# A change to a kernel

A Trainium2 kernel in raw Bass for eight cores. Each change is traced through the code before it is run; then its result is given, and at the end why.

## The inputs

From the reference program:

~~~python
kernel_name = 'mk_recurrent_d1_jaxref_2048_cbf732'
def setup_inputs(seed: int = 0):
    np.random.seed(seed)
    _w = jnp.asarray
    def _L0_attn_setup():
        import jax, jax.numpy as jnp
        import numpy as np
        D_MODEL = 2048
        NHEAD = 16
        LN_EPS = 1e-05
        key = jax.random.key(seed)
        ks = jax.random.split(key, 6)
        scale = 1.0 / np.sqrt(D_MODEL)
        return {'x': jax.random.normal(ks[0], (4, 4096, D_MODEL), dtype=jnp.float32), 'Wq': jax.random.normal(ks[1], (D_MODEL, D_MODEL), dtype=jnp.float32) * scale, 'Wv': jax.random.normal(ks[2], (D_MODEL, D_MODEL), dtype=jnp.float32) * scale, 'Wg': jax.random.normal(ks[3], (D_MODEL, D_MODEL), dtype=jnp.float32) * scale, 'Wo': jax.random.normal(ks[4], (D_MODEL, D_MODEL), dtype=jnp.float32) * scale, 'beta': jnp.full((NHEAD,), -0.2, dtype=jnp.float32), 'ln_g': jnp.ones((D_MODEL,), dtype=jnp.float32), 'ln_b': jnp.zeros((D_MODEL,), dtype=jnp.float32)}
    _L0_attn_in = _L0_attn_setup()
    def _L0_ffn_setup():
        import jax, jax.numpy as jnp
        import numpy as np
        DIM = 2048
        INNER = 4 * DIM
        EPS = 1e-05
        def simple_rms_norm(x):
            d = x.shape[-1]
            n = jnp.linalg.norm(x, axis=-1, keepdims=True)
            return x / jnp.maximum(n, 1e-12) * jnp.sqrt(jnp.asarray(d, x.dtype))
        def activation_quant(x):
            scale = 127.0 / jnp.clip(jnp.max(jnp.abs(x), axis=-1, keepdims=True), EPS)
            return jnp.clip(jnp.round(x * scale), -128, 127) / scale
        def weight_quant(w):
            scale = 1.0 / jnp.clip(jnp.mean(jnp.abs(w)), EPS)
            return jnp.clip(jnp.round(w * scale), -1, 1) / scale
        def ste(x, q):
            return x + jax.lax.stop_gradient(q - x)
        def bitlinear158(x, w):
            xn = simple_rms_norm(x)
            xq = ste(xn, activation_quant(xn))
            wq = ste(w, weight_quant(w))
            return jnp.einsum('bsi,oi->bso', xq, wq)
        key = jax.random.key(seed)
        k1, k2, k3 = jax.random.split(key, 3)
        x = jax.random.normal(k1, (4, 2048, DIM), dtype=jnp.float32)
        w1 = jax.random.normal(k2, (INNER, DIM), dtype=jnp.float32) * DIM ** (-0.5)
        w2 = jax.random.normal(k3, (DIM, INNER), dtype=jnp.float32) * INNER ** (-0.5)
        return {'x': x, 'w1': w1, 'w2': w2}
    _L0_ffn_in = _L0_ffn_setup()
    _d = {
        "L0_attn_x": _L0_attn_in["x"],
        "L0_attn_Wq": _L0_attn_in["Wq"],
        "L0_attn_Wv": _L0_attn_in["Wv"],
        "L0_attn_Wg": _L0_attn_in["Wg"],
        "L0_attn_Wo": _L0_attn_in["Wo"],
        "L0_attn_beta": _L0_attn_in["beta"],
        "L0_attn_ln_g": _L0_attn_in["ln_g"],
        "L0_attn_ln_b": _L0_attn_in["ln_b"],
        "L0_ffn_w1": _L0_ffn_in["w1"],
        "L0_ffn_w2": _L0_ffn_in["w2"],
    }
    _x0 = _d["L0_attn_x"]
    _d["L0_attn_x"] = jax.random.normal(jax.random.fold_in(jax.random.key(seed), 1), (2, 16384, 2048), dtype=_x0.dtype)
    del _x0
    return _d
~~~

## The kernel

This version passes the check below. Parts that the changes do not touch are left out, as marked.

~~~python
import numpy as np
import ml_dtypes
import concourse.bass as bass
import concourse.mybir as mybir
from concourse.bass_utils import run_bass_kernel_spmd
from contextlib import ExitStack
F32 = mybir.dt.float32
BF16 = mybir.dt.bfloat16
FP8 = mybir.dt.float8e4
I32 = mybir.dt.int32
AF = mybir.ActivationFunctionType
ALU = mybir.AluOpType
# ... lines 13 to 16 left out
TOK = 4096
# ... lines 18 to 21 left out
SQD = 45.254833995939045
# ... lines 23 to 29 stand in the diff
EARLY_AT = (0, 4, 10)
# ... lines 31 to 33 left out
        self.sem, self.n, self.table = sem, 0, table
    def up(self, *name, k=1):
        self.n += k
        if name:
            self.table[name] = self.n
        return k
    def mark(self, *name):
        self.table[name] = self.n
    def at(self, *name):
        return self.table.get(name, 1)
# ... lines 44 to 50 stand in the diff
    return [ABS_BASE[st] + g for g in share(ABS_SHARE[st], s)]
# ... lines 52 to 55 left out
    return [k for k in range(12, 25) if slot_step(k) == s]
# ... lines 57 to 62 stand in the diff
    return share(QUANT_SHARE[st], s)
def ring_attn(hf, st, c):
    return 64 * hf + 16 * st + c
# ... lines 66 to 83 left out
def quad_tile(qd, t):
    a, pz = divmod(qd, 2)
# ... lines 86 to 108 left out
def _program(nc, tables):
# ... lines 110 to 128 left out
    with ExitStack() as ctx:
        base = (nc.sbuf_base + 63) // 64 * 64
        spot = [0]
        def at(name, width, dtyp, off):
            return nc.alloc_sbuf_tensor_at(name, [128, width], dtyp, offset=base + off)
        OX, OY, ORING, OZ = 0, 65536, 131072, 147456
        OXT, OROW, OMACC, OBG, OQST, OP, OSM = 163840, 172032, 176128, 178176, 194560, 198656, 206848
        xn = at("xn", 32768, BF16, OX)
        y = at("y", 32768, BF16, OY)
        wr = [at(f"wr{i}", 2048, BF16, ORING + 4096 * i) for i in range(4)]
        sumy = at("sumy", 2048, F32, OZ)
        sumq = at("sumq", 2048, F32, OZ + 8192)
        xs = [at(f"xs{i}", 2048, F32, OZ + 8192 * i if i < 2 else OY + 8192 * (i - 2)) for i in range(4)]
        xt = [at(f"xt{i}", 512, F32, OXT + 2048 * i) for i in range(4)]
        xti = [at(f"xti{i}", 512, I32, OXT + 2048 * i) for i in range(4)]
        meanb = at("meanb", 512, F32, OROW)
        rsb = at("rsb", 512, F32, OROW + 2048)
        macc = [at("macc0", 512, F32, OMACC), at("macc1", 512, F32, OP + 4096)]
        bg = [at(f"bg{i}", 1024, F32, OBG + 4096 * i) for i in range(4)]
        bgi = [at(f"bgi{i}", 1024, I32, OBG + 4096 * i) for i in range(4)]
# ... lines 149 to 165 left out
        vt = [at(f"vt{i}", 512, F32, OX + 49152 + 2048 * i) for i in range(2)]
        sg = [at(f"sg{i}", 512, F32, OX + 53248 + 2048 * i) for i in range(2)]
        sin = [at(f"sin{i}", 512, BF16, OX + 57344 + 1024 * i) for i in range(4)]
# ... lines 169 to 175 left out
        sg4 = [at(f"sg4{i}", 512, F32, OX + 53248 + 2048 * i if i < 2 else OQST + 2048 * (i - 2)) for i in range(4)]
# ... lines 177 to 182 left out
        xres = [at(f"xres{i}", 512, F32, OP + 2048 * i) for i in range(4)]
# ... lines 184 to 218 left out
        BASE = [small(f"BASE{i}", 64, BF16) for i in range(2)]
        zsum = small("zsum", 8)
        cons = small("cons", 2)
        wcol = small("wcol", 8)
        fh = small("fh", 32)
        assert OSM + spot[0] <= 212800, spot[0]
        ps = [ctx.enter_context(nc.psum_tensor(f"ps{i}", [128, 512], F32)) for i in range(8)]
        def tally(name):
            return Tally(ctx.enter_context(nc.semaphore(name)), tables.setdefault(name, {}))
        T = tally("t_done")
        V = tally("v_done")
        S = tally("s_done")
# ... lines 231 to 234 left out
        P = tally("p_done")
        PF = [[tally(f"pref_loaded{h}{j}") for j in range(4)] for h in range(5)]
        BG = [tally(f"bg_loaded{i}") for i in range(4)]
# ... lines 238 to 241 left out
        XR = [tally(f"res_loaded{i}") for i in range(4)]
        SI = [tally(f"s_loaded{i}") for i in range(4)]
# ... lines 244 to 246 left out
        def xn_at(c, n):
            return xn[:, 2048 * c + 512 * n:2048 * c + 512 * n + 512]
        def y_at(c, n):
            return y[:, 2048 * c + 512 * n:2048 * c + 512 * n + 512]
        def tok(t, n):
            return t[:, 512 * n:512 * n + 512]
# ... lines 253 to 284 left out
        def sync(b):
            def load_x(n, m):
                i = 4 * n + m
                if n == 4 and m < 2:
                    b.wait_ge(V.sem, V.at("yg", 0, 63))
                elif i >= 4:
                    b.wait_ge(V.sem, V.at("xst", i - 4 if i < 6 else i - 2))
                r = 512 * n + 128 * m
                k = xs_at(i)
                b.dma_start(out=xs[k][:, :], in_=x_d[r:r + 128, :]).then_inc(XS[k].sem, XS[k].up("x", i, k=16))
# ... lines 295 to 309 stand in the diff
                if g < 4:
                    b.wait_ge(T.sem, T.at("pz", 22))
                elif g < 260:
# ... lines 313 to 315 left out
                b.dma_start(out=bg[g % 4][:, :], in_=bg_src(k)).then_inc(BG[g % 4].sem, BG[g % 4].up("bg", g, k=16))
# ... lines 317 to 337 left out
            for st in (GV, GG, GO):
                for s in range(64):
# ... lines 340 to 353 stand in the diff
                        load_pair(QUANT_BASE[st] + j)
                    if st == GO and s % 2 == 1:
# ... lines 356 to 359 left out
                b.wait_ge(T.sem, T.at("blk", r - 4))
# ... lines 361 to 393 left out
        def pool(b):
# ... lines 395 to 397 left out
                    b.wait_ge(T.sem, T.at("blk", r - 4))
                b.dma_start(out=wr[r % 4][:, :], in_=W_d[st][c]).then_inc(RG[r % 4].sem, RG[r % 4].up("w", r, k=16))
            def load_pref(g):
                old = home_before(g)
                if old >= 0:
                    b.wait_ge(T.sem, T.at("pz", old))
                elif PREF_HOME[g] == 4:
# ... lines 405 to 407 left out
                    b.dma_start(out=t[:, :], in_=xp_d[128 * i:128 * i + 128, :]).then_inc(sem.sem, sem.up("p", i, k=16))
# ... lines 409 to 415 stand in the diff
                if c == 0:
                    b.tensor_copy(tok(sumy, n), y_at(c, n)).then_inc(P.sem, P.up("sumy", hf, s))
                else:
                    b.wait_ge(P.sem, P.at("sumy", hf, s - 4))
                    b.tensor_tensor(tok(sumy, n), tok(sumy, n), y_at(c, n), ALU.add).then_inc(P.sem, P.up("sumy", hf, s))
# ... lines 421 to 424 left out
                    b.wait_ge(P.sem, P.at("sumq", hf, s - 4))
                b.tensor_tensor(tok(sumq, n), tok(sumq, n), sqt[s % 2][:, :], ALU.add).then_inc(P.sem, P.up("sumq", hf, s))
# ... lines 427 to 447 left out
            for k in range(16, 128):
                if k + 3 < 128:
                    load_w((k + 3) // 64, (k + 3) // 16 % 4, (k + 3) % 16)
                hf, st, c = k // 64, k // 16 % 4, k % 16
                if st == GV:
                    for s in range(4 * c, 4 * c + 4):
                        add_sum(hf, s)
# ... lines 455 to 460 stand in the diff
            for i in range(2):
                b.wait_ge(SS[i].sem, SS[i].at("s", 1, 14 + i))
            def load_xq(blk, c):
                i = 128 + 16 * blk + c
                b.wait_ge(V.sem, V.at("xqi", i - 4))
                b.wait_ge(S.sem, S.at("xq", i - 4))
                b.dma_start(out=xt[i % 4][:, :], in_=xT_d[blk, c]).then_inc(XP[i % 4].sem, XP[i % 4].up("xt", i, k=16))
# ... lines 468 to 478 left out
                        b.wait_ge(T.sem, T.at("up", 0, 63))
# ... lines 480 to 488 left out
            def load_units(blk, x):
                for j in range(4):
                    u = 4 * x + j
                    b.wait_ge(OS[j].sem, OS[j].n)
                    b.dma_start(out=two(xres[j][:, :]), in_=unit(xT_d, blk, u)).then_inc(XR[j].sem, XR[j].up("x", blk, u, k=16))
                    hi, th = QUADRANT[x]
                    oc, t0 = 8 * hi + 2 * j, 512 * (blk % 4) + 256 * th
                    b.dma_start(out=two(sin[j][:, :]), in_=s_d[blk // 4, oc:oc + 2, :, t0:t0 + 256].rearrange("o p t -> p o t")
# ... lines 497 to 508 stand in the diff
                b.dma_start(out=unit(out_d, blk, u), in_=two(xres[j][:, :])).then_inc(OS[j].sem, OS[j].up("o", blk, u, k=16))
# ... lines 510 to 518 left out
            for pz in range(4):
                for j in range(4):
                    oc = 4 * pz + j
                    if pz > 0:
                        b.wait_ge(OS[j].sem, OS[j].n)
                    b.dma_start(out=xres[j][:, :], in_=xT_d[0, oc]).then_inc(XR[j].sem, XR[j].up("x", 0, oc, k=16))
                    b.dma_start(out=sin[j][:, :], in_=s_d[0, oc, :, 0:512]).then_inc(SI[j].sem, SI[j].up("s", 0, oc, k=16))
                for qd in QUADS[pz]:
                    for i in range(5):
                        store_combo(qd, i)
# ... lines 529 to 535 stand in the diff
                    if blk == 1:
# ... lines 537 to 549 left out
        def vector(b):
            def own():
                b.wait_ge(V.sem, V.n)
# ... lines 553 to 555 left out
            def x_sub(n, m):
                i = 4 * n + m
                h = xs_at(i)
                b.wait_ge(XS[h].sem, XS[h].at("x", i))
                own()
                for k in range(4):
                    b.bn_stats(bst[:, 6 * k:6 * k + 6], xs[h][:, 512 * k:512 * k + 512]
                               ).then_inc(V.sem, V.up("xst", i))
                own()
                b.bn_aggr(mv[:, 2 * m:2 * m + 2], bst[:, :]).then_inc(V.sem, V.up())
                if m == 3:
                    own()
                    b.tensor_copy(MEAN[:, 4 * n:4 * n + 4], mv[:, 0:8:2]).then_inc(V.sem, V.up())
                    own()
                    b.tensor_copy(VAR[:, 4 * n:4 * n + 4], mv[:, 1:8:2]).then_inc(V.sem, V.up("xvar", n))
            def x_rows(n, banks):
                b.wait_ge(T.sem, T.at("bmean", n))
# ... lines 573 to 579 stand in the diff
            def x_max(n, c):
                i = 16 * n + c
# ... lines 582 to 587 stand in the diff
                    b.tensor_tensor(acc[:, :], acc[:, :], xsq[i % 2][:, :], ALU.max).then_inc(V.sem, V.up("xmax", i))
            def x_chunk(n, c):
                i = 16 * n + c
                t = xt[i % 4]
                b.wait_ge(XT[i % 4].sem, XT[i % 4].at("xt", i))
                own()
# ... lines 594 to 604 stand in the diff
                own()
                b.reciprocal(f[:, 16:24], f[:, 8:16]).then_inc(V.sem, V.up())
                own()
                b.scalar_tensor_tensor(f[:, 16:24], f[:, 0:8], 0.5, f[:, 16:24], ALU.mult, ALU.mult).then_inc(V.sem, V.up())
                own()
                b.scalar_tensor_tensor(f[:, 8:16], f[:, 8:16], 0.5, f[:, 16:24], ALU.mult, ALU.add).then_inc(V.sem, V.up())
            def x_final(n, bank):
                cc = slice(4 * n, 4 * n + 4)
                b.wait_ge(T.sem, T.at("mtr", n))
                own()
                b.reduce_max(fx[:, 0:4], ps[bank][:, :].rearrange("p (m f) -> p m f", m=4), AX.X
                             ).then_inc(V.sem, V.up("xmx", n))
                b.tensor_tensor(fx[:, 4:8], RS[:, cc], RS[:, cc], ALU.mult).then_inc(V.sem, V.up())
                own()
                b.scalar_tensor_tensor(fx[:, 4:8], VAR[:, cc], float(D), fx[:, 4:8], ALU.mult, ALU.mult
                                       ).then_inc(V.sem, V.up())
                own()
                b.tensor_scalar(fx[:, 0:8], fx[:, 0:8], 1e-34, None, ALU.max).then_inc(V.sem, V.up("xn2", n))
                b.wait_ge(S.sem, S.at("xnrm", n))
                refine(fx)
                own()
                b.tensor_scalar(fx[:, 12:16], fx[:, 12:16], 1e-12, None, ALU.max).then_inc(V.sem, V.up())
                own()
                b.reciprocal(fx[:, 16:20], fx[:, 12:16]).then_inc(V.sem, V.up())
                own()
                b.tensor_scalar(fx[:, 16:20], fx[:, 16:20], SQD, None, ALU.mult).then_inc(V.sem, V.up())
                own()
                b.tensor_tensor(fx[:, 20:24], fx[:, 8:12], RS[:, cc], ALU.mult).then_inc(V.sem, V.up())
                own()
                b.tensor_tensor(fx[:, 20:24], fx[:, 20:24], fx[:, 16:20], ALU.mult).then_inc(V.sem, V.up())
                own()
                b.tensor_scalar(fx[:, 20:24], fx[:, 20:24], 1e-5, None, ALU.max).then_inc(V.sem, V.up())
                own()
                b.reciprocal(fx[:, 0:4], fx[:, 20:24]).then_inc(V.sem, V.up())
                b.tensor_scalar(E1[:, cc], fx[:, 20:24], 1.0 / 127.0, None, ALU.mult).then_inc(V.sem, V.up())
                own()
                b.scalar_tensor_tensor(fx[:, 0:4], fx[:, 16:20], 127.0, fx[:, 0:4], ALU.mult, ALU.mult
                                       ).then_inc(V.sem, V.up())
                own()
                b.tensor_tensor(AQ[:, cc], fx[:, 0:4], RS[:, cc], ALU.mult).then_inc(V.sem, V.up("xfin", n))
# ... lines 645 to 697 left out
                b.wait_ge(X.sem, X.at("xt", i))
# ... lines 699 to 701 left out
                b.tensor_tensor(xti[i % 4][:, :], xt[i % 4][:, :], rsb[:, :], ALU.mult).then_inc(V.sem, V.up("xqi", i))
# ... lines 703 to 726 left out
            b.wait_ge(T.sem, T.at("pz", 23))
# ... lines 728 to 740 left out
# ... lines 741 to 753 stand in the diff
            def quant_share(st, s, n=64):
                for j in (quant_steps(st, s) if n == 64 else share(QUANT_SHARE[st], s, n)):
                    quant_pair(QUANT_BASE[st] + j)
            for hf in range(2):
                if hf == 1:
                    b.wait_ge(S.sem, S.at("abs", 255))
                    own()
                    b.reduce_sum(wcol[:, 0:1], absw[:, 0:128], AX.X).then_inc(V.sem, V.up())
                    b.reduce_sum(wcol[:, 1:2], absw[:, 128:256], AX.X).then_inc(V.sem, V.up("wtot"))
                    b.wait_ge(T.sem, T.at("wtot"))
                    own()
# ... lines 765 to 771 stand in the diff
                            own()
                            b.tensor_scalar(E1[:, :], E1[:, :], wcol[:, 2:3], None, ALU.mult).then_inc(V.sem, V.up("e1"))
                        quant_share(Q, s)
                for s, (c, n) in enumerate(steps(hf, GV)):
# ... lines 776 to 779 left out
                    b.wait_ge(T.sem, T.at("mm", hf, GV, s))
# ... lines 781 to 798 left out
                b.wait_ge(P.sem, P.at("sumq", hf, 63))
                for n in range(4):
                    own()
                    b.tensor_tensor(nrmt[n % 2][:, :], tok(sumy, n), tok(sumy, n), ALU.mult).then_inc(V.sem, V.up())
                    b.wait_ge(T.sem, T.at("ymsq", hf, n))
                    own()
                    b.scalar_tensor_tensor(tok(sumq, n), ps[4 + n][:, :], 1.0 / D, nrmt[n % 2][:, :],
# ... lines 806 to 812 stand in the diff
                    b.wait_ge(V.sem, V.at("nrm2", hf, s))
                    b.scalar_tensor_tensor(y_at(c1, n1), nrmt[s % 2][:, :], lnb[:, c1:c1 + 1], gate[s % 4][:, :],
                                           ALU.add, ALU.mult).then_inc(V.sem, V.up("yg", hf, s))
                for s, (c, n) in enumerate(steps(hf, GG)):
                    own()
                    b.tensor_tensor(nrmt[s % 2][:, :], y_at(c, n), tok(sumy, n), ALU.subtract
                                    ).then_inc(V.sem, V.up("nrm1", hf, s))
# ... lines 820 to 825 stand in the diff
                        quant_share(GG, s)
# ... lines 827 to 844 stand in the diff
# ... lines 845 to 847 left out
                        quant_share(GO, s)
# ... lines 849 to 852 left out
                b.wait_ge(T.sem, T.at("up", blk, ic))
# ... lines 854 to 859 left out
            def up_stats(blk, ic):
# ... lines 861 to 871 left out
                elif blk > 0:
                    b.tensor_tensor(hsum[p][:, :], hsum[p][:, :], hsq[i % 2][:, :], ALU.add
                                    ).then_inc(V.sem, V.up("acc", blk, ic))
# ... lines 875 to 900 stand in the diff
# ... lines 901 to 919 left out
            def t_ops(blk, p, k0, k1):
                (ha, ta, sign), (hb, tb) = (T_PAIR[p][0] + (T_PAIR[p][2],)), T_PAIR[p][1]
                for kc in range(k0, k1):
# ... lines 923 to 926 left out
                        b.wait_ge(T.sem, T.at("blk", ring_down(blk, 8 * p0 + 2 * a0 + 1)))
                    b.tensor_tensor(t_at(t), h_at(blk, 32 * ha + kc)[:, 256 * ta:256 * ta + 256],
                                    h_at(blk, 32 * hb + kc)[:, 256 * tb:256 * tb + 256],
                                    ALU.add if sign > 0 else ALU.subtract).then_inc(V.sem, V.up("t", blk, p, kc))
            def part(t, i):
                return t[:, 512 * i:512 * i + 512]
# ... lines 933 to 939 stand in the diff
                b.tensor_tensor(two(vt[u % 2][:, :]), two(vt[u % 2][:, :]), e2_half(QUADRANT[u // 4][1]), ALU.mult
# ... lines 941 to 1069 left out
        def scalar(b):
            def own():
                b.wait_ge(S.sem, S.n)
# ... lines 1073 to 1078 left out
            def x_rs(n):
                b.wait_ge(V.sem, V.at("xvar", n))
                own()
                b.activation(lnv[:, :], VAR[:, 4 * n:4 * n + 4], AF.Ln, bias=eps).then_inc(S.sem, S.up())
                own()
                b.activation(RS[:, 4 * n:4 * n + 4], lnv[:, :], AF.Exp, scale=-0.5).then_inc(S.sem, S.up("xrs", n))
            def x_nrm(n):
                b.wait_ge(V.sem, V.at("xn2", n))
                b.activation(fx[:, 8:16], fx[:, 0:8], AF.Sqrt).then_inc(S.sem, S.up("xnrm", n))
            def x_sq(n, c):
                i = 16 * n + c
                b.wait_ge(V.sem, V.at("xc", i))
                if i >= 2:
                    b.wait_ge(V.sem, V.at("xmax", i - 2))
                b.activation(xsq[i % 2][:, :], xt[i % 4][:, :], AF.Square).then_inc(S.sem, S.up("xsq", i))
# ... lines 1094 to 1108 left out
            def pref_base(g):
# ... lines 1110 to 1112 left out
                    b.wait_ge(T.sem, T.at("pz", g - 2))
                for jj in range(4):
                    b.activation(BASE[p][:, 16 * jj:16 * jj + 16], expc[p][:, 16 * jj:16 * jj + 16], AF.Exp,
                                 bias=pbias[p][:, jj:jj + 1]).then_inc(S.sem, S.up("base", g))
# ... lines 1117 to 1123 left out
            def evac(hf, st, s, c, n, bank):
                b.wait_ge(T.sem, T.at("mm", hf, st, s))
                if st == Q:
                    if hf == 1 and s == 0:
                        b.wait_ge(T.sem, T.at("mm", 0, GO, 63))
# ... lines 1129 to 1135 left out
                else:
# ... lines 1137 to 1140 left out
                    b.activation(sst[c % 2][:, 512 * n:512 * n + 512], ps[bank][:, :], AF.Copy
                                 ).then_inc(S.sem, S.up("ev", hf, st, s))
            def absmean(st, s):
                for g in abs_share(st, s):
# ... lines 1145 to 1150 stand in the diff
                for c in range(16):
                    x_sq(n, c)
# ... lines 1153 to 1184 left out
            def q_conv(blk, c):
                i = 128 + 16 * blk + c
                b.wait_ge(V.sem, V.at("xqi", i))
                if blk < 2 and c == 0:
                    b.wait_ge(T.sem, T.at("mm", 1, GG, 63))
                b.activation(xq[blk % 2][:, 512 * c:512 * c + 512], xti[i % 4][:, :], AF.Copy
                             ).then_inc(S.sem, S.up("xq", i))
            for hf in range(2):
                if hf == 1:
                    for s, (c, n) in enumerate(steps(1, Q)):
# ... lines 1195 to 1200 stand in the diff
                        b.wait_ge(P.sem, P.at("sumq", hf, s - 2))
                    if hf == 1 and s < 2:
                        b.wait_ge(SS[1].sem, SS[1].at("s", 0, 15))
                    if c == 0:
                        b.activation(tok(sumq, n), y_at(c, n), AF.Square).then_inc(S.sem, S.up("ysq", hf, s))
                    else:
# ... lines 1207 to 1237 stand in the diff
                i = 64 * blk + ic
# ... lines 1239 to 1255 left out
                    square(blk, ic)
# ... lines 1257 to 1262 stand in the diff
                                q_conv(blk + 1, k)
# ... lines 1264 to 1289 left out
                for u in range(16):
# ... lines 1291 to 1303 stand in the diff
            b.wait_ge(V.sem, V.at("init"))
            def spread(bank, src, n):
                for m in range(4):
                    mm = b.matmul(ps[bank][:, 128 * m:128 * m + 128], wide(src[:, 4 * n + m:4 * n + m + 1]), ident[:, :],
                                  start=True, stop=True)
                return mm
            def x_rows(n, banks):
                b.wait_ge(S.sem, S.at("xrs", n))
                if n > 0:
                    b.wait_ge(V.sem, V.at("rsb", n - 1))
                spread(banks[0], MEAN, n).then_inc(T.sem, T.up("bmean", n))
                spread(banks[1], RS, n).then_inc(T.sem, T.up("brs", n))
            def x_maxes(n, bank):
                b.wait_ge(V.sem, V.at("xmax", 16 * n + 15))
                for m in range(4):
                    mm = b.matmul(ps[bank][:, 128 * m:128 * m + 128], macc_of(n)[:, 128 * m:128 * m + 128], ident[:, :],
                                  start=True, stop=True)
                mm.then_inc(T.sem, T.up("mtr", n))
            def pref_group(g):
                b.wait_ge(S.sem, S.at("base", g))
                for jj in range(4):
                    i = 4 * g + jj
                    for k in range(4):
                        mm = b.matmul(ps[4 + k][0:16, :], BASE[g % 2][:, 16 * jj:16 * jj + 16],
# ... lines 1328 to 1337 left out
                mm.then_inc(T.sem, T.up("mm", hf, st, s))
# ... lines 1339 to 1357 left out
                    b.wait_ge(P.sem, P.at("xn", 16 * n + 15))
# ... lines 1359 to 1375 left out
            for dc in range(16):
                mm = b.matmul(ps[7][:, 16 * dc:16 * dc + 16], zb[0:16, 128 * dc:128 * dc + 128], id16[0:16, :],
# ... lines 1378 to 1380 left out
            for hf in range(2):
                if hf == 1:
                    for s, (c, n) in enumerate(steps(1, Q)):
                        if s == 1:
                            b.wait_ge(V.sem, V.at("wtot"))
                            b.matmul(ps[4][:, 0:2], ones[:, :], wcol[:, 0:2], start=True, stop=True
                                     ).then_inc(T.sem, T.up("wtot"))
# ... lines 1388 to 1394 stand in the diff
                    if s >= 4:
                        b.wait_ge(V.sem, V.at("scan", hf, s - 4))
                    else:
                        b.wait_ge(S.sem, S.at("ev", hf, Q, 63))
                        b.wait_ge(V.sem, V.at("xmx", 3 if hf == 0 else 7))
                    if hf == 0 and n == 0:
# ... lines 1401 to 1403 left out
                        for dc in range(16):
                            mm = b.matmul(ps[4][:, c:c + 1], wr[r % 4][:, 128 * dc:128 * dc + 128],
                                          zT[:, 16 * dc + c:16 * dc + c + 1], start=(dc == 0), stop=(dc == 15))
                        mm.then_inc(T.sem, T.up("carry", c))
                    project(hf, GV, s, c, n, s % 4)
                for s, (c, n) in enumerate(steps(hf, GG)):
                    if s >= 4:
                        b.wait_ge(S.sem, S.at("ev", hf, GG, s - 4))
# ... lines 1412 to 1435 stand in the diff
                    if c == 0:
                        b.wait_ge(V.sem, V.at("yg", hf, 60 + n))
                    project(hf, GO, s, c, n, s % 4)
            def up(blk, ic):
                r = ring_up(blk, ic // 2)
                bank = up_bank(blk, ic)
                if ic >= EARLY + 4 or 4 <= ic < EARLY:
                    b.wait_ge(V.sem, V.at("u", blk, ic - 4))
                elif ic >= EARLY and blk == 0:
                    b.wait_ge(S.sem, S.at("ev", 1, GO, 60 + ic - EARLY))
                elif ic >= EARLY and blk == 1:
                    b.wait_ge(V.sem, V.at("v", 0, 8 + ic - EARLY))
                elif ic >= EARLY:
                    b.wait_ge(V.sem, V.at("sum", blk - 1, 8 + ic - EARLY))
                elif blk == 0:
                    b.wait_ge(V.sem, V.at("qrow", 1, 2))
                elif blk == 1:
                    b.wait_ge(V.sem, V.at("u", 0, EARLY - 4 + ic))
                elif blk == 2:
                    b.wait_ge(V.sem, V.at("qrow", 2, 2))
                else:
                    b.wait_ge(V.sem, V.at("u", blk - 1, 60 + ic))
                if ic % 2 == 0:
                    b.wait_ge(RF[r % 4].sem, RF[r % 4].at("w", r))
                if ic == 0:
                    b.wait_ge(S.sem, S.at("xq", 128 + 16 * blk + 15))
                for dc in range(16):
                    mm = b.matmul(ps[bank][:, :], wf[r % 4][:, 2048 * (ic % 2) + 128 * dc:2048 * (ic % 2) + 128 * dc + 128],
                                  xq[blk % 2][:, 512 * dc:512 * dc + 512], start=(dc == 0), stop=(dc == 15))
                mm.then_inc(T.sem, T.up("up", blk, ic))
                if ic % 2 == 1:
                    T.mark("blk", r)
# ... lines 1468 to 1503 left out
                        mm.then_inc(T.sem, T.up("blk", r))
# ... lines 1505 to 1556 left out
                            mm.then_inc(T.sem, T.up("blk", r))
# ... lines 1558 to 1594 left out
        xc = np.ascontiguousarray(x[seq, t0:t0 + TOK])
# ... lines 1596 to 1610 left out
~~~

## The check

Each version is built for the chip and then run in the instruction-level simulator with its race detector on. The run must end, and the outputs must be finite and agree with the reference within bounds. A version can fail by a data race, a semaphore race, a deadlock, NaN or inf, wrong values, a read of memory that it has not written, or a refusal by the build. The simulator fills memory that was never written with NaN and refuses most reads of bytes that still belong to an earlier tile.

## Change 1, to the kernel above

~~~diff
--- before.py
+++ after.py
@@ -23,7 +23,7 @@
 SQI = 90.50966799187809
 Q, GV, GG, GO = 0, 1, 2, 3
 ABS_SHARE = {0: 24, 1: 90, 2: 100, 3: 42}
-QUANT_SHARE = {0: 42, 1: 16, 2: 14, 3: 32, 4: 24}
+QUANT_SHARE = {0: 36, 1: 20, 2: 20, 3: 32, 4: 20}
 EARLY = 8
 NE = EARLY // 2
 SPLIT = 5
@@ -44,7 +44,7 @@
 def share(total, s, steps=64):
     return range(total * s // steps, total * (s + 1) // steps)
 ABS_BASE = {0: 0, 1: 24, 2: 114, 3: 214}
-QUANT_BASE = {0: 0, 1: 42, 2: 58, 3: 72, 4: 104}
+QUANT_BASE = {0: 0, 1: 36, 2: 56, 3: 76, 4: 108}
 def abs_share(st, s):
     if st == 0:
         return [ABS_BASE[0] + g for g in share(ABS_SHARE[0], s - 48, 16)] if s >= 48 else []
@@ -57,6 +57,10 @@
 def home_before(g):
     old = [i for i in range(g) if PREF_HOME[i] == PREF_HOME[g]]
     return old[-1] if old else -1
+def o0_step(i):
+    return 5 + i * 58 // 63
+def o0_chunks(s):
+    return [divmod(i + 64, 16) for i in range(64) if o0_step(i) == s]
 def quant_steps(st, s):
     if st == Q:
         return share(QUANT_SHARE[Q], s, 56) if s < 56 else []
@@ -295,15 +299,15 @@
             def load_xt(n, c):
                 i = 16 * n + c
                 if i >= 4:
-                    if i < 68:
-                        b.wait_ge(P.sem, P.at("xn", i - 4))
-                    else:
-                        b.wait_ge(V.sem, V.at("xn", i - 4))
+                    b.wait_ge(P.sem, P.at("xn", i - 4))
                     b.wait_ge(S.sem, S.at("xsq", i - 4))
                 b.dma_start(out=xt[i % 4][:, :], in_=xT_d[n, c]).then_inc(XT[i % 4].sem, XT[i % 4].up("xt", i, k=16))
             def load_xq(blk, c):
                 i = 128 + 16 * blk + c
-                b.wait_ge(V.sem, V.at("xn", i - 4) if i < 132 else V.at("xqi", i - 4))
+                if i < 132:
+                    b.wait_ge(P.sem, P.at("xn", i - 4))
+                else:
+                    b.wait_ge(V.sem, V.at("xqi", i - 4))
                 b.wait_ge(S.sem, S.at("xq", i - 4) if i >= 132 else S.at("xsq", i - 4))
                 b.dma_start(out=xt[i % 4][:, :], in_=xT_d[blk, c]).then_inc(XT[i % 4].sem, XT[i % 4].up("xt", i, k=16))
             def load_bg(g, k):
@@ -340,14 +344,14 @@
                     for g in abs_share(st, s):
                         load_bg(g, g)
                     if st == GO:
-                        n, r = 4 + s // 16, s % 16
                         if s < 4:
                             load_x(4, s)
-                        if n < 7 and r in (8, 10, 12, 14):
-                            load_x(n + 1, (r - 8) // 2)
-                        if r >= 8:
-                            load_xt(n, 2 * (r - 8))
-                            load_xt(n, 2 * (r - 8) + 1)
+                            load_xt(4, s)
+                        for n, c in o0_chunks(s):
+                            if (n, c) < (7, 12):
+                                load_xt(n + (c + 4) // 16, (c + 4) % 16)
+                            if n < 7 and c in (1, 2, 5, 8):
+                                load_x(n + 1, (1, 2, 5, 8).index(c))
             for st in range(4):
                 for s in range(64):
                     for j in quant_steps(st, s):
@@ -409,7 +413,9 @@
             def x_norm(n, c):
                 i = 16 * n + c
                 b.wait_ge(V.sem, V.at("xc", i))
-                b.tensor_tensor(xn_at(c, n), xt[i % 4][:, :], rsb[:, :], ALU.mult).then_inc(P.sem, P.up("xn", i))
+                if n >= 4 and c == 0:
+                    b.wait_ge(T.sem, T.at("mm", 0, GG, 60 + n - 4))
+                b.tensor_tensor(xn_at(c, n % 4), xt[i % 4][:, :], rsb[:, :], ALU.mult).then_inc(P.sem, P.up("xn", i))
             def add_sum(hf, s):
                 c, n = divmod(s, 4)
                 b.wait_ge(V.sem, V.at("y", hf, s))
@@ -455,6 +461,10 @@
                         if c > 0:
                             add_square(hf, s)
                 if st == GO:
+                    if hf == 0:
+                        for s in range(4 * c, 4 * c + 4):
+                            for xnn, xc in o0_chunks(s):
+                                x_norm(xnn, xc)
                     b.wait_ge(S.sem, S.at("ev", hf, GO, 4 * c + 3))
                     b.dma_start(out=s_d[hf, c], in_=sst[c % 2][:, :]
                                 ).then_inc(SS[c % 2].sem, SS[c % 2].up("s", hf, c, k=16))
@@ -497,12 +507,13 @@
                                 ).then_inc(SI[j].sem, SI[j].up("s", blk, u, k=16))
             def finish(blk, u):
                 j = u % 4
+                t = sg4[j if blk else j % 2]
                 b.wait_ge(S.sem, S.at("silu", blk, u))
                 b.wait_ge(SI[j].sem, SI[j].at("s", blk, u))
-                b.tensor_tensor(sg4[j][:, :], sg4[j][:, :], sin[j][:, :], ALU.mult).then_inc(P.sem, P.up("gs", blk, u))
+                b.tensor_tensor(t[:, :], t[:, :], sin[j][:, :], ALU.mult).then_inc(P.sem, P.up("gs", blk, u))
                 b.wait_ge(XR[j].sem, XR[j].at("x", blk, u))
                 b.wait_ge(P.sem, P.at("gs", blk, u))
-                b.tensor_tensor(xres[j][:, :], xres[j][:, :], sg4[j][:, :], ALU.add).then_inc(P.sem, P.up("fin", blk, u))
+                b.tensor_tensor(xres[j][:, :], xres[j][:, :], t[:, :], ALU.add).then_inc(P.sem, P.up("fin", blk, u))
             def store_unit(blk, u):
                 j = u % 4
                 b.wait_ge(P.sem, P.at("fin", blk, u))
@@ -529,7 +540,8 @@
                     load_quad(qd + 1)
                 for j in range(4):
                     oc = 4 * pz + j
-                    b.wait_ge(V.sem, V.at("out", 0, oc))
+                    finish(0, oc)
+                    b.wait_ge(P.sem, P.at("fin", 0, oc))
                     b.dma_start(out=out_d[0, oc], in_=xres[j][:, :]).then_inc(OS[j].sem, OS[j].up("o", 0, oc, k=16))
             for blk in range(1, 8):
                 for ic in range(EARLY, 64):
@@ -573,7 +585,7 @@
                 own()
                 b.tensor_copy(meanb[:, :], ps[banks[0]][:, :]).then_inc(V.sem, V.up("meanb", n))
                 b.wait_ge(T.sem, T.at("brs", n))
-                if 0 < n <= 4:
+                if n > 0:
                     b.wait_ge(P.sem, P.at("xn", 16 * n - 1))
                 own()
                 b.tensor_copy(rsb[:, :], ps[banks[1]][:, :]).then_inc(V.sem, V.up("rsb", n))
@@ -582,6 +594,8 @@
                 b.wait_ge(S.sem, S.at("xsq", i))
                 own()
                 acc = macc_of(n)
+                if c == 0 and n > 4:
+                    b.wait_ge(T.sem, T.at("mtr", n - 1))
                 if c == 0:
                     b.tensor_copy(acc[:, :], xsq[i % 2][:, :]).then_inc(V.sem, V.up("xmax", i))
                 else:
@@ -594,11 +608,6 @@
                 b.tensor_tensor(t[:, :], t[:, :], meanb[:, :], ALU.subtract).then_inc(V.sem, V.up("xc", i))
                 if c > 0:
                     x_max(n, c - 1)
-                if n >= 4:
-                    if c == 0:
-                        b.wait_ge(T.sem, T.at("mm", 0, GG, 60 + n - 4))
-                    b.wait_ge(V.sem, V.at("xc", i))
-                    b.tensor_tensor(xn_at(c, n % 4), t[:, :], rsb[:, :], ALU.mult).then_inc(V.sem, V.up("xn", i))
                 if c == 15:
                     x_max(n, c)
             def refine(f):
@@ -741,13 +750,9 @@
             def quant_pair(j):
                 for hh in range(2):
                     g = 256 + 2 * j + hh
-                    b.wait_ge(BG[g % 4].sem, BG[g % 4].at("bg", g))
-                    col = wcol[:, 4:5] if j < 64 else wcol[:, 5:6]
-                    own()
-                    b.tensor_scalar(bgi[g % 4][:, :], bg[g % 4][:, :], col, None, ALU.mult).then_inc(V.sem, V.up())
+                    b.wait_ge(S.sem, S.at("qs", g))
                     if hh == 0 and j >= 2:
                         b.wait_ge(QS[j % 2].sem, QS[j % 2].at("q", j - 2))
-                    own()
                     b.tensor_scalar(qst[j % 2][:, 1024 * hh:1024 * hh + 1024], bgi[g % 4][:, :], 1.0, -1.0,
                                     ALU.min, ALU.max, saturate=False).then_inc(V.sem, V.up("qf", g))
                 V.mark("quant", j)
@@ -765,7 +770,7 @@
                     b.tensor_scalar(wcol[:, 2:4], ps[4][:, 0:2], 1.0 / (INNER * D), 1e-5, ALU.mult, ALU.max
                                     ).then_inc(V.sem, V.up("wmean"))
                     own()
-                    b.reciprocal(wcol[:, 4:6], wcol[:, 2:4]).then_inc(V.sem, V.up())
+                    b.reciprocal(wcol[:, 4:6], wcol[:, 2:4]).then_inc(V.sem, V.up("wscale"))
                     for s in range(64):
                         if s == 4:
                             x_final(7, 5)
@@ -806,7 +811,6 @@
                                            ALU.mult, ALU.subtract).then_inc(V.sem, V.up())
                     own()
                     b.tensor_scalar(tok(sumq, n), tok(sumq, n), 0.0, None, ALU.max).then_inc(V.sem, V.up("yvar", hf, n))
-                b.wait_ge(S.sem, S.at("yrs", hf))
                 def gated(s):
                     c1, n1 = divmod(s, 4)
                     b.wait_ge(S.sem, S.at("ev", hf, GG, s))
@@ -820,6 +824,8 @@
                     if s > 0:
                         gated(s - 1)
                     b.wait_ge(V.sem, V.at("nrm1", hf, s))
+                    if s < 4:
+                        b.wait_ge(S.sem, S.at("yrs", hf, s))
                     b.scalar_tensor_tensor(nrmt[s % 2][:, :], nrmt[s % 2][:, :], lng[:, c:c + 1], tok(sumq, n),
                                            ALU.mult, ALU.mult).then_inc(V.sem, V.up("nrm2", hf, s))
                     if hf == 1:
@@ -827,18 +833,16 @@
                 gated(63)
                 for s in range(64):
                     if hf == 0:
-                        n, r = 4 + s // 16, s % 16
                         if s < 4:
                             x_sub(4, s)
-                        if r == 3 and n > 4:
-                            x_final(n - 1, 5)
-                        if r == 7:
-                            x_rows(n, (6, 7))
-                        if r >= 8:
-                            x_chunk(n, 2 * (r - 8))
-                            x_chunk(n, 2 * (r - 8) + 1)
-                        if n < 7 and r in (9, 11, 13, 15):
-                            x_sub(n + 1, (r - 9) // 2)
+                        for n, c in o0_chunks(s):
+                            if c == 0:
+                                x_rows(n, (6, 7))
+                            x_chunk(n, c)
+                            if n > 4 and c == 3:
+                                x_final(n - 1, 5)
+                            if n < 7 and c in (1, 4, 7, 10):
+                                x_sub(n + 1, (1, 4, 7, 10).index(c))
                     else:
                         if s in (3, 36):
                             q_rows(s // 32, (5, 6, 7))
@@ -875,26 +879,13 @@
             def down_evac(blk, pz):
                 def scale(j):
                     b.wait_ge(T.sem, T.at("down", blk, pz))
+                    if 4 * pz + j >= 2:
+                        b.wait_ge(S.sem, S.at("silu", blk, 4 * pz + j - 2))
                     own()
                     b.tensor_tensor(vt[j % 2][:, :], ps[4 * (pz % 2) + j][:, :], e2b[:, :], ALU.mult
                                     ).then_inc(V.sem, V.up("v", blk, 4 * pz + j))
-                def finish(j):
-                    oc = 4 * pz + j
-                    b.wait_ge(S.sem, S.at("silu", blk, oc))
-                    b.wait_ge(SI[j].sem, SI[j].at("s", blk, oc))
-                    b.tensor_tensor(sg[j % 2][:, :], sg[j % 2][:, :], sin[j][:, :], ALU.mult).then_inc(V.sem, V.up())
-                    b.wait_ge(XR[j].sem, XR[j].at("x", blk, oc))
-                    own()
-                    b.tensor_tensor(xres[j][:, :], xres[j][:, :], sg[j % 2][:, :], ALU.add
-                                    ).then_inc(V.sem, V.up("out", blk, oc))
-                scale(0)
-                scale(1)
-                finish(0)
-                scale(2)
-                finish(1)
-                scale(3)
-                finish(2)
-                finish(3)
+                for j in range(4):
+                    scale(j)
             def combo(qd, piece):
                 i, q = divmod(piece, 4)
                 k = (5 * qd + i) % 4
@@ -933,7 +924,7 @@
             def out_unit(blk, u, x, y):
                 if u >= 2:
                     b.wait_ge(S.sem, S.at("silu", blk, u - 2))
-                elif blk > 1:
+                else:
                     b.wait_ge(S.sem, S.at("silu", blk - 1, 14 + u))
                 b.tensor_tensor(vt[u % 2][:, :], x, y, ALU.add).then_inc(V.sem, V.up("sum", blk, u))
                 b.wait_ge(V.sem, V.at("sum", blk, u))
@@ -1145,6 +1136,15 @@
                     b.wait_ge(BG[g % 4].sem, BG[g % 4].at("bg", g))
                     b.activation(bg[g % 4][:, :], bg[g % 4][:, :], AF.Abs, accum_out=absw[:, g:g + 1]
                                  ).then_inc(S.sem, S.up("abs", g))
+            def quant_scale(st, s, n=64):
+                for j in (quant_steps(st, s) if n == 64 else share(QUANT_SHARE[st], s, n)):
+                    j += QUANT_BASE[st]
+                    for g in (256 + 2 * j, 257 + 2 * j):
+                        b.wait_ge(BG[g % 4].sem, BG[g % 4].at("bg", g))
+                        if g == 256:
+                            b.wait_ge(V.sem, V.at("wscale"))
+                        b.activation(bgi[g % 4][:, :], bg[g % 4][:, :], AF.Copy,
+                                     scale=wcol[:, 4:5] if j < 64 else wcol[:, 5:6]).then_inc(S.sem, S.up("qs", g))
             order = q0_steps()
             x_rs(0)
             for n in range(4):
@@ -1195,6 +1195,10 @@
                         if s == 4:
                             x_nrm(7)
                         evac(1, Q, s, c, n, s % 4)
+                        if s > 0:
+                            quant_scale(Q, s - 1)
+                        if s == 63:
+                            quant_scale(Q, 63)
                 for s, (c, n) in enumerate(steps(hf, GV)):
                     b.wait_ge(V.sem, V.at("y", hf, s))
                     if s >= 6:
@@ -1207,31 +1211,37 @@
                         b.activation(sqt[s % 2][:, :], y_at(c, n), AF.Square).then_inc(S.sem, S.up("ysq", hf, s))
                     if hf == 0:
                         absmean(GV, s)
+                    else:
+                        quant_scale(GV, s)
                 for s, (c, n) in enumerate(steps(hf, GG)):
                     evac(hf, GG, s, c, n, s % 4)
                     if s == 3:
-                        b.wait_ge(V.sem, V.at("yvar", hf, 3))
-                        b.activation(sumq[:, :], sumq[:, :], AF.Ln, bias=eps).then_inc(S.sem, S.up())
-                        own()
-                        b.activation(sumq[:, :], sumq[:, :], AF.Exp, scale=-0.5).then_inc(S.sem, S.up("yrs", hf))
+                        for k in range(4):
+                            b.wait_ge(V.sem, V.at("yvar", hf, k))
+                            b.activation(tok(sumq, k), tok(sumq, k), AF.Ln, bias=eps).then_inc(S.sem, S.up())
+                            own()
+                            b.activation(tok(sumq, k), tok(sumq, k), AF.Exp, scale=-0.5).then_inc(S.sem, S.up("yrs", hf, k))
                     if hf == 0:
                         absmean(GG, s)
+                    else:
+                        quant_scale(GG, s)
                 for s, (c, n) in enumerate(steps(hf, GO)):
-                    if hf == 0:
-                        xnn, r = 4 + s // 16, s % 16
-                        if r == 3 and xnn > 4:
-                            x_nrm(xnn - 1)
-                        if r == 5:
-                            x_rs(xnn)
-                        if r >= 8:
-                            x_sq(xnn, 2 * (r - 8))
-                            x_sq(xnn, 2 * (r - 8) + 1)
                     evac(hf, GO, s, c, n, s % 4)
                     if hf == 0:
+                        if s == 4:
+                            x_rs(4)
+                        for xnn, xc in o0_chunks(s):
+                            x_sq(xnn, xc)
+                            if xnn > 4 and xc == 3:
+                                x_nrm(xnn - 1)
+                            if xnn < 7 and xc == 11:
+                                x_rs(xnn + 1)
                         absmean(GO, s)
-                    elif s % 2 == 1 and s > 3:
-                        k = (s - 5) // 2
-                        q_conv(k // 16, k % 16)
+                    else:
+                        if s % 2 == 1 and s > 3:
+                            k = (s - 5) // 2
+                            q_conv(k // 16, k % 16)
+                        quant_scale(GO, s)
             for k in (30, 31):
                 q_conv(1, k % 16)
             def square(blk, ic):
@@ -1257,6 +1267,8 @@
             for blk in range(8):
                 for ic in range(EARLY if blk else 0, 64):
                     up_act(blk, ic)
+                    if blk == 0 and ic % 2 == 1:
+                        quant_scale(4, ic // 2, 32)
                     if 1 <= blk < 7:
                         for k in range(16):
                             if q_step(blk, k) == ic:
@@ -1291,13 +1303,13 @@
                     b.wait_ge(V.sem, V.at("v", blk, u))
                     if blk == 0:
                         if u >= 2:
-                            b.wait_ge(V.sem, V.at("out", 0, u - 2))
+                            b.wait_ge(P.sem, P.at("fin", 0, u - 2))
                         b.activation(sg[u % 2][:, :], vt[u % 2][:, :], AF.Silu).then_inc(S.sem, S.up("silu", 0, u))
                     else:
                         if u >= 4:
                             b.wait_ge(P.sem, P.at("fin", blk, u - 4))
-                        elif blk > 1:
-                            b.wait_ge(P.sem, P.at("fin", blk - 1, 12 + u))
+                        else:
+                            b.wait_ge(P.sem, P.at("fin", blk - 1, 12 + u if blk > 1 else 15))
                         b.activation(sg4[u % 4][:, :], vt[u % 2][:, :], AF.Silu).then_inc(S.sem, S.up("silu", blk, u))
         def tensor(b):
             b.wait_ge(CL.sem, CL.at("all"))
@@ -1388,7 +1400,7 @@
                         if s == 3:
                             x_maxes(7, 5)
                         b.wait_ge(S.sem, S.at("ev", 1, Q, s - 4) if s >= 4 else S.at("ev", 0, GO, 60 + s))
-                        b.wait_ge(V.sem, V.at("xn", 16 * (4 + n) + 15))
+                        b.wait_ge(P.sem, P.at("xn", 16 * (4 + n) + 15))
                         project(1, Q, s, c, n, s % 4)
                 for s, (c, n) in enumerate(steps(hf, GV)):
                     r = ring_attn(hf, GV, c)
@@ -1412,24 +1424,26 @@
                     else:
                         b.wait_ge(V.sem, V.at("scan", hf, 60 + s))
                     project(hf, GG, s, c, n, s % 4)
-                    if s == 3:
-                        b.wait_ge(P.sem, P.at("sumy", hf, 63))
+                    if s == 2:
                         for k in range(4):
+                            b.wait_ge(P.sem, P.at("sumy", hf, 60 + k))
                             b.matmul(ps[4 + k][:, :], ones[:, :], tok(sumy, k), start=True, stop=True
                                      ).then_inc(T.sem, T.up("ymean", hf, k))
-                    if s == 4:
-                        b.wait_ge(P.sem, P.at("sumq", hf, 63))
+                    if s == 3:
                         for k in range(4):
+                            b.wait_ge(P.sem, P.at("sumq", hf, 60 + k))
                             b.wait_ge(V.sem, V.at("ymean", hf, k))
                             b.matmul(ps[4 + k][:, :], ones[:, :], tok(sumq, k), start=True, stop=True
                                      ).then_inc(T.sem, T.up("ymsq", hf, k))
                 for s, (c, n) in enumerate(steps(hf, GO)):
                     if hf == 0:
-                        xnn, r = 4 + s // 16, s % 16
-                        if r == 2 and xnn > 4:
-                            x_maxes(xnn - 1, 5)
-                        if r == 7:
-                            x_rows(xnn, (6, 7))
+                        if s == 5:
+                            x_rows(4, (6, 7))
+                        for xnn, xc in o0_chunks(s):
+                            if xnn > 4 and xc == 0:
+                                x_maxes(xnn - 1, 5)
+                            if xnn < 7 and xc == 15:
+                                x_rows(xnn + 1, (6, 7))
                     elif s in (2, 34):
                         q_rows(s // 32, (5, 6, 7))
                     b.wait_ge(S.sem, S.at("ev", hf, GO, s - 4) if s >= 4 else S.at("ev", hf, GG, 60 + s))
~~~

### Trace

1. Hunks in order.
- QUANT_SHARE and QUANT_BASE are re-split.
- o0_step and o0_chunks spread the 64 second-half chunks over GO steps 5 to 63.
- load_xt and load_xq wait on P "xn"; the GO loads follow o0_chunks.
- Pool x_norm takes n >= 4, writes xn_at(c, n % 4) and runs in hf 0 GO.
- Pool finish also serves block 0, with sg4[j % 2].
- Vector: x_rows waits P "xn" for every n > 0. x_max gains a "mtr" wait, x_chunk loses its multiply, and quant_pair loses its scaling and waits S "qs".
- The reciprocal is named "wscale", and "yrs" becomes per n.
- down_evac keeps only the scaling, and out_unit always waits on "silu".
- Scalar: new quant_scale writes bgi from bg. It is called in hf 1 Q (one step late), GV, GG, GO and in block 0 up. The GO order changes.
- Tensor: hf 1 Q waits P "xn"; ymean and ymsq move one step earlier; GO x_rows and x_maxes follow o0_chunks.

2. Shares: 36+20+20+32+20 = 128, and the bases 0, 36, 56, 76, 108 are their running sums. The last pair is 127, so g reaches 511. Consistent.

3. o0_step: i=0 gives 5, i=1 gives 5, i=15 gives 18, i=16 gives 19, i=63 gives 63. Does the GO chain close on itself?
- Tensor at step 18 runs x_rows(5), which needs S "xrs" 5. Scalar issues that at chunk 11 (step 15), from V "xvar" 5 at chunk 10 (step 14).
- Tensor at step 19 runs x_maxes(4), which needs xmax 79, reached at vector step 18 with xsq 79 from scalar step 18. Scalar gets there after evac 18, which only needs mm 18.
- Vector x_rows(5) at step 19 needs P "xn" 79. Pool issues it in its c=4 group (steps 16 to 19), before that group's "ev" 19 wait.
- x_final(4) and x_nrm(4) both sit at chunk 3. Vector raises "xn2" first, and scalar has only x_sq(5,3) before x_nrm, which needs xc and xmax of earlier chunks.

No cycle appears in this part.

4. The xt and xn buffers: could a load overwrite a live slot? load_xt(i) waits both P "xn" i-4 and S "xsq" i-4. Those are the only remaining readers, and each follows V "xc". The xn overwrite for n=4 waits T mm(0, GG, 60), the last GG product of token group 0 (s = 4c+n, c=15). GO takes y by its "yg" wait. rsb is rewritten only after P "xn" 16n-1. macc is rewritten only after T "mtr" n-1 for n > 4. These accesses are ordered.

5. Quantising operands: quant_scale reads `bg[g % 4]` after BG and writes the int32 alias in place, element for element in SBUF, with a [P,1] scale from wcol. wcol[:, 4:6] is covered by `V.at("wscale")` at g = 256, and later groups follow on the same queue. The Trainium skill does not say how ScalarE rounds on an int32 write, so a rounding difference stays possible. The load wait for g >= 260 is among lines left out.

6. Do vector and scalar interleave consistently in hf 1 Q? This is a new cross-engine dependency, so it is run by hand.
- Vector loop: `for s in range(64): if s == 4: x_final(7, 5)`, later the E1 multiply, then `quant_share(Q, s)`.
- quant_steps(Q, s) is range(36s//56, 36(s+1)//56). s=0: range(0,0). s=1: range(0,1), pair 0. s=2: range(1,1). s=3: 108//56=1 to 144//56=2, pair 1.
- Scalar loop, per s: `if s == 4: x_nrm(7)`, then evac(1,Q,s), then `if s > 0: quant_scale(Q, s - 1)`. Pair 0 is therefore scaled in scalar step 2, and pair 1 in scalar step 4, after x_nrm(7).

7. Is pair 0 reachable? Scalar step 2 needs mm(1,Q,2). Tensor step 1 needs V "wtot", which vector raises before its T "wtot" wait, and "wscale" then follows. Pair 0 completes (g 256, 257), and vector passes s=1 and s=2.

8. Now pair 1. Vector at s=3 enters quant_pair(1), and its first instruction is `b.wait_ge(S.sem, S.at("qs", g))` with g=258.
- S "qs" 258 is issued by scalar only in step 4, behind x_nrm(7) and evac(1,Q,4).
- x_nrm(7) begins with `b.wait_ge(V.sem, V.at("xn2", 7))`.
- "xn2" 7 is raised inside x_final(7, 5), which vector issues at s=4, after the quant_pair(1) wait in its own program.

Vector waits for scalar's qs 258, and scalar waits for vector's xn2 7. Could the counters be met some other way? S is one rising count, incremented by scalar instructions, and the qs 258 value lies above xnrm 7 in scalar's order. V's count for xn2 7 lies above qf 258 in vector's order. Each engine's stream stops at its wait, so neither count can rise. Tensor's x_maxes(7) at s=3 does not help, since it only supplies "mtr" 7. The cycle is closed on every schedule.

Was this cycle present before? The removed quant_pair scaled on vector itself after BG and took no wait on S, so the cycle comes from the added "qs" wait together with the one-step lag.

9. Remaining places, briefly.
- ymean at GG s=2 waits each "sumy", and ymsq waits "sumq" and V "ymean"; both are per bank.
- Per-n "yrs" is waited at s < 4, the first use of each tok(sumq, n).
- Block 0 finish uses sg4[0..1], the addresses of sg[0..1]. Silu waits P "fin" u-2 there, and vt reuse waits "silu" two back.

Nothing there fails sooner by the printed lines.

10. Weighing: the vector/scalar cycle in the second half's Q stage is certain. The int32 rounding question would show only in outputs that this run never reaches. The GO part reached earlier looks ordered. The forecast is a hang, with vector at the wait for qs 258 and scalar at the wait for xn2 7.

Verdict before the run: it deadlocks (chance of passing: 3 in 100).

### Result

The version deadlocked.

~~~text
DeadlockException: Deadlock detected!
simulate(): machine quiescent with 5 timeline(s) still parked — deadlock:
  Core 0: DVE waits for ACT, ACT waits for DVE.
  Core 0: DVE is stuck at I-10026 (EventSemaphore, just before kernel.py:756): s_done (Sem102) is 895 and must be >= 898. ACT I-24256 (Activation, kernel.py:1078) would add 1, but comes 1 instruction after I-24255, where ACT is stuck; 3330 more instructions would add to it.
  Core 0: ACT is stuck at I-24255 (EventSemaphore, just before kernel.py:1078): v_done (Sem101) is 1413 and must be >= 1419. DVE I-10027 (TensorScalarPtr, kernel.py:756) would add 1, but comes 1 instruction after I-10026, where DVE is stuck; 5095 more instructions would add to it.
  Core 0: PE is stuck at I-37871 (EventSemaphore, just before kernel.py:1348): s_done (Sem102) is 895 and must be >= 897. ACT I-24256 (Activation, kernel.py:1078) would add 1, but comes 1 instruction after I-24255, where ACT is stuck; 3330 more instructions would add to it.
  Core 0: PL is stuck at I-4351 (EventSemaphore, just before kernel.py:403): t_done (Sem100) is 410 and must be >= 414. PE I-37889 (Matmult, kernel.py:1348) would add 1, but comes 18 instructions after I-37871, where PE is stuck; 1239 more instructions would add to it.
  Core 0: SP is stuck at I-1182 (EventSemaphore, just before kernel.py:323): v_done (Sem101) is 1413 and must be >= 1415. DVE I-10027 (TensorScalarPtr, kernel.py:756) would add 1, but comes 1 instruction after I-10026, where DVE is stuck; 5095 more instructions would add to it.
~~~

## Why change 1 failed

Another version passed the same check. Against the failing version:

~~~diff
--- before.py
+++ after.py
@@ -772,7 +772,7 @@
                     own()
                     b.reciprocal(wcol[:, 4:6], wcol[:, 2:4]).then_inc(V.sem, V.up("wscale"))
                     for s in range(64):
-                        if s == 4:
+                        if s == 0:
                             x_final(7, 5)
                             own()
                             b.tensor_scalar(E1[:, :], E1[:, :], wcol[:, 2:3], None, ALU.mult).then_inc(V.sem, V.up("e1"))
@@ -1192,13 +1192,11 @@
             for hf in range(2):
                 if hf == 1:
                     for s, (c, n) in enumerate(steps(1, Q)):
-                        if s == 4:
+                        if s == 2:
                             x_nrm(7)
                         evac(1, Q, s, c, n, s % 4)
-                        if s > 0:
-                            quant_scale(Q, s - 1)
-                        if s == 63:
-                            quant_scale(Q, 63)
+                        if s >= 2:
+                            quant_scale(Q, s - 2)
                 for s, (c, n) in enumerate(steps(hf, GV)):
                     b.wait_ge(V.sem, V.at("y", hf, s))
                     if s >= 6:
@@ -1304,7 +1302,7 @@
                     if blk == 0:
                         if u >= 2:
                             b.wait_ge(P.sem, P.at("fin", 0, u - 2))
-                        b.activation(sg[u % 2][:, :], vt[u % 2][:, :], AF.Silu).then_inc(S.sem, S.up("silu", 0, u))
+                        b.activation(sg4[u % 2][:, :], vt[u % 2][:, :], AF.Silu).then_inc(S.sem, S.up("silu", 0, u))
                     else:
                         if u >= 4:
                             b.wait_ge(P.sem, P.at("fin", blk, u - 4))
@@ -1397,7 +1395,6 @@
                             b.wait_ge(V.sem, V.at("wtot"))
                             b.matmul(ps[4][:, 0:2], ones[:, :], wcol[:, 0:2], start=True, stop=True
                                      ).then_inc(T.sem, T.up("wtot"))
-                        if s == 3:
                             x_maxes(7, 5)
                         b.wait_ge(S.sem, S.at("ev", 1, Q, s - 4) if s >= 4 else S.at("ev", 0, GO, 60 + s))
                         b.wait_ge(P.sem, P.at("xn", 16 * (4 + n) + 15))
~~~

The fault is a circular wait between the vector and scalar streams in the second half's Q stage. The new `b.wait_ge(S.sem, S.at("qs", g))` makes vector's `quant_share(Q, 3)`, pair 1 (g = 258), wait for scalar. Scalar runs `quant_scale(Q, s - 1)`, so that pair comes at s = 4, behind `x_nrm(7)`. `x_nrm(7)` waits "xn2", raised by `x_final(7, 5)`, which vector issues only at its own s = 4.

The counts agree. From `s_done` 895, `x_nrm(7)` makes 896, evac 4 makes 897 and qs 258 makes 898. From `v_done` 1413, the two qf make 1414 and 1415 and `x_final` reaches "xn2" at 1419. PE, PL and SP park behind this.

The repair moves `x_final(7, 5)` to s = 0, ahead of every qs wait. It places `x_maxes(7, 5)` at tensor step 1, to supply "mtr", and `x_nrm(7)` at s = 2, with the scaling two steps late. It cures the cycle. The other changed line, `sg4[u % 2]` in place of `sg[u % 2]`, names the same addresses and has no part in it. No share is lost, since Q shares are empty from s = 56.

In the starting kernel `x_final` and `x_nrm` also stood at s = 4, but `quant_pair` scaled on vector itself and waited on no scalar result.

The deciding rule comes from the code, with the skill's strict FIFO queues and unsatisfiable waits: a chip would hang too.

The trace in hindsight. The forecast was right. Steps 6 to 8 decided it: they placed pair 1 at vector step 3 and scalar step 4, and named both parked waits, as the message shows.

Step 3 has one false phrase: `x_sq(5,3)` "needs xc and xmax of earlier chunks". It waits "xc" 83, its own chunk, and "xmax" 81. Vector raises both before `x_final`, so the conclusion holds.

The int32 rounding doubt in step 5 is closed for this check by the passing version, which keeps `quant_scale`; the chip's rounding was not run. Step 5 also left the bg load wait open, on left-out lines. The message does not show that wait: SP is parked at 1415, which is qf 259, just before line 323, three lines past the transfer of `load_bg`.

To carry over. When work moves from one engine to another behind a new wait, list both engines' program orders step by step around existing handshakes between them, and check that no wait stands ahead of the instruction which the other engine needs first.
